# A change to a kernel

A Trainium2 kernel in raw Bass. Each change is traced through the code before it is run; then its result is given, and at the end why.

## The inputs

From the reference program:

~~~python
kernel_name = 'mk_gnn_resnorm_d1_gnn_r32_19520d'
_drawn_inputs = setup_inputs
def setup_inputs(seed: int=0):
    np.random.seed(seed)
    _w = jnp.asarray
    def _rec_inputs():
        import jax
        import jax.numpy as jnp
        _gk = jax.random.key(seed)
        x = -0.0008691 + 1 * jax.random.normal(jax.random.fold_in(_gk, 1), (3125, 64), jnp.float32)
        _s = jax.random.randint(jax.random.fold_in(_gk, 2), (25000,), 0, 3125, jnp.int32)
        _d = jax.random.randint(jax.random.fold_in(_gk, 3), (25000,), 0, 3125, jnp.int32)
        _loop = jnp.arange(3125, dtype=jnp.int32)
        src = jnp.concatenate([_s, _d, _loop])
        dst = jnp.concatenate([_d, _s, _loop])
        _o = jnp.argsort(dst, stable=True)
        src = src[_o]
        dst = dst[_o]
        edge_attr_8 = -0.000153872 + 1.00011 * jax.random.normal(jax.random.fold_in(_gk, 12), (53125, 8), jnp.float32)
        return (x, src, dst, edge_attr_8)
    x, src, dst, edge_attr_8 = _rec_inputs()
    def _L0_gnn_setup():
        import jax, jax.numpy as jnp
        import numpy as np
        N_NODES = 625
        N_EDGES = 31250
        C = 64
        H = 64
        N_BASIS = 8
        key = jax.random.key(seed)
        ks = jax.random.split(key, 10)
        def glorot(k, shape):
            fan_in, fan_out = (shape[0], shape[1])
            lim = np.sqrt(6.0 / (fan_in + fan_out)).astype(np.float32)
            return jax.random.uniform(k, shape, jnp.float32, -lim, lim)
        return {'p': jax.random.normal(ks[0], (N_NODES, C), jnp.float32), 'idx_i': jax.random.randint(ks[1], (N_EDGES,), 0, N_NODES), 'idx_j': jax.random.randint(ks[2], (N_EDGES,), 0, N_NODES), 'basis': jax.random.normal(ks[3], (N_EDGES, N_BASIS), jnp.float32), 'pp_W': glorot(ks[4], (C, C)), 'pp_b': jnp.zeros((C,), jnp.float32), 'pi_W1': glorot(ks[5], (2 * C, H)), 'pi_b1': jnp.zeros((H,), jnp.float32), 'pi_W2': glorot(ks[6], (H, H * N_BASIS)), 'ii_W': glorot(ks[7], (H, C)), 'ii_b': jnp.zeros((C,), jnp.float32)}
    _L0_gnn_all = _L0_gnn_setup()
    _L0_gnn_in = {k: v for k, v in _L0_gnn_all.items() if k in ('pp_W', 'pp_b', 'pi_W1', 'pi_b1', 'pi_W2', 'ii_W', 'ii_b')}
    del _L0_gnn_all
    return {'x': x, 'src': src, 'dst': dst, 'edge_attr_8': edge_attr_8, 'L0_gnn_pp_W': _L0_gnn_in['pp_W'], 'L0_gnn_pp_b': _L0_gnn_in['pp_b'], 'L0_gnn_pi_W1': _L0_gnn_in['pi_W1'], 'L0_gnn_pi_b1': _L0_gnn_in['pi_b1'], 'L0_gnn_pi_W2': _L0_gnn_in['pi_W2'], 'L0_gnn_ii_W': _L0_gnn_in['ii_W'], 'L0_gnn_ii_b': _L0_gnn_in['ii_b']}
def setup_inputs(seed=0):
    import zlib
    import numpy as np
    out = dict(_drawn_inputs(seed))
    spreads = {'L0_gnn_pp_b': (0.0, 0.1), 'L0_gnn_pi_b1': (0.0, 0.1), 'L0_gnn_ii_b': (0.0, 0.1)}
    factors = {}
    for name, (base, spread) in spreads.items():
        noise = np.random.default_rng([zlib.crc32(name.encode()), seed]).standard_normal(out[name].shape)
        drawn = base * np.exp(spread * noise) if base else spread * noise
        out[name] = jnp.asarray(drawn.astype(out[name].dtype))
    for name, factor in factors.items():
        out[name] = (out[name] * factor).astype(out[name].dtype)
    return out
~~~

## The kernel

This version passes the check below. Parts that the changes do not touch are left out, as marked.

~~~python
import concourse.bass as bass
from concourse import mybir
from contextlib import ExitStack
F32 = mybir.dt.float32
F16 = mybir.dt.float16
BF16 = mybir.dt.bfloat16
I32 = mybir.dt.int32
U32 = mybir.dt.uint32
ALU = mybir.AluOpType
ACT = mybir.ActivationFunctionType
AX = mybir.AxisListType
def gnn_residual_norm_kernel(nc, x, src, dst, basis, pp_w, pp_b, pi_w1, pi_b1, pi_w2, ii_w, ii_b, out):
    P = 128
    N, C = x.shape
# ... lines 15 to 27 stand in the diff
    assert HALF % 4 == 0 and SB_COLS <= 512
    BLK = -(-HALF // P)
    FULL = HALF // BLK
    HTAIL = (HALF - FULL * BLK, REST - FULL * BLK)
    USED = FULL + 1
    assert all(0 < n < BLK for n in HTAIL) and 96 <= FULL < P
    TABLE_CHUNKS = ((0, 8), (8, BLK))
# ... lines 35 to 42 stand in the diff
            return ctx.enter_context(nc.sbuf_tensor(name, shape, dt))
        def sem(name):
            return ctx.enter_context(nc.semaphore(name))
        bank = [ctx.enter_context(nc.psum_tensor(f"bank{i}", [P, 512], F32)) for i in range(8)]
# ... lines 47 to 53 stand in the diff
        w1_diag = sb("w1_diag", [P, 2, 2, H])
        b1_row = sb("b1_row", [P, 2, H])
        ppb_col = sb("ppb_col", [P, 1])
        w2_sb = sb("w2_sb", [H, H * NB])
        iib_row = sb("iib_row", [P, C])
        iiw_sb = sb("iiw_sb", [H, C])
        ident = sb("ident", [P, P])
        node_i = sb("node_i", [P, HALF], I32)
        node_row = sb("node_row", [P, HALF], F16)
        x_pairs = sb("x_pairs", [P, BLK, 2, C])
        x_turned = sb("x_turned", [P, BLK * USED])
        p1_turned = sb("p1_turned", [P, BLK * USED])
        ab_sb = sb("ab_sb", [P, 2, 2, BLK, H])
        ident16 = sb("ident16", [P, P], F16)
        w2_turned = sb("w2_turned", [H, NB, 2, H])
        v_f = sb("v_f", [P, NB * C])
        v_parts = sb("v_parts", [P, 2, NB * C], F16)
# ... lines 71 to 79 stand in the diff
        h_parts = sb("h_parts", [P, 2, TG, 2, H], F16)
        h_turned = sb("h_turned", [P, 2, TG, P], F16)
        prod = sb("prod", [P, 2, TG, NB + 1, C])
        z_sb = sb("z_sb", [P, 2, TG, C])
        msg = sb("msg", [P, 2, TG, C])
        split = sb("split", [P, 2, TG, 2, C], F16)
        parts = sb("parts", [P, 2, TG, 2, 2, C], F16)
        onehot = sb("onehot", [P, 2, TG, HALF], F16)
        agg = sb("agg", [P, USED * BLK])
        y = sb("y", [P, 2, BLK, C])
        sq = sb("sq", [P, 2, BLK, C])
        x_sum = sb("x_sum", [P, 2, BLK])
        xc = sb("xc", [P, 2, BLK, C])
        centre = sb("centre", [P, P])
        mean_of = sb("mean_of", [P, P])
        var = sb("var", [P, 2, BLK])
        std = sb("std", [P, 2, BLK])
        rstd = sb("rstd", [P, 2, BLK])
        eps = sb("eps", [P, 1])
        root_eps = sb("root_eps", [P, 1])
        s_index = sem("s_index")
        s_basis = sem("s_basis")
# ... lines 102 to 106 left out
        s_pre = sem("s_pre")
# ... lines 108 to 110 left out
        s_dve = sem("s_dve")
        s_pairs = sem("s_pairs")
        s_xt = sem("s_xt")
        s_xc = sem("s_xc")
        s_p1 = sem("s_p1")
        s_th = sem("s_th")
        s_a_ps = sem("s_a_ps")
        s_b_ps = sem("s_b_ps")
        s_a = sem("s_a")
        s_b = sem("s_b")
        s_w2t = sem("s_w2t")
# ... lines 122 to 128 stand in the diff
        h_added = sem("h_added")
        h_high = sem("h_high")
        h_ready = sem("h_ready")
        h_transposed = sem("h_transposed")
        h_copied = sem("h_copied")
        hv_ready = sem("hv_ready")
        act_products = sem("act_products")
        dve_products = sem("dve_products")
# ... lines 137 to 151 left out
        y_rstd = sem("y_rstd")
        normed = sem("normed")
        stored = sem("stored")
        block = ctx.enter_context(nc.Block())
        def by_partition(t):
            return [t[h * HALF:h * HALF + FULL * BLK, :].rearrange("(p j) c -> p j c", j=BLK) for h in range(2)]
        def last_nodes(t, h):
            lo = h * HALF + FULL * BLK
# ... lines 160 to 185 stand in the diff
                    sp.dma_start(whole[:, lo:hi, :], y[0:FULL, h, lo:hi, :]).then_inc(stored, 16)
                    if lo == 0:
                        sp.dma_start(last_nodes(out, h), y[FULL:USED, h, 0:HTAIL[h], :]).then_inc(stored, 16)
            sp.wait_ge(stored, 16 * (2 * len(CHUNKS) + 2))
        @block.gpsimd
        def _(pool):
            pool.memset(w_diag[:, :, :], 0.0)
            pool.memset(w1_diag[:, :, :, :], 0.0).then_inc(s_wclear, 1)
            pool.memset(ident[:, :], 0.0).then_inc(s_ident, 1)
# ... lines 195 to 222 stand in the diff
            step = [0]
            def chain(inst):
# ... lines 225 to 234 stand in the diff
            for lo, hi in CHUNKS:
# ... lines 236 to 255 stand in the diff
                          ).then_inc(s_w2c, 1)
            dve.wait_ge(s_v, 1)
            chain(v.tensor_copy(v_f[:, :], bank[5][:, :]))
            chain(v.tensor_copy(v_parts[:, 0, :], v_f[:, :]))
            v.tensor_tensor(v_parts[:, 1, :], v_f[:, :], v_parts[:, 0, :], ALU.subtract).then_inc(s_vc, 1)
            dve.wait_ge(s_iota, 1)
# ... lines 262 to 272 stand in the diff
                last = v.memset(mean_of[64 * h:64 * h + 64, C * h:C * h + C], 1.0 / C)
            chain(last)
            v.tensor_tensor(centre[:, :], ident[:, :], mean_of[:, :], ALU.subtract).then_inc(s_centre, 1)
            chain(v.tensor_reduce(x_sum[0:USED, :, :], x_sb[0:USED, :, :, :], axis=AX.X, op=ALU.add))
            chain(v.scalar_tensor_tensor(out=xc[0:USED, :, :, :].rearrange("p h j c -> p (h j) c"),
                                         in0=x_sum[0:USED, :, :].rearrange("p h j -> p (h j)").unsqueeze(2).to_broadcast([USED, 2 * BLK, C]),
# ... lines 279 to 293 stand in the diff
                v.tensor_copy(h_parts[:, slot, :, 0, :], h_sb[:, slot, :, :]).then_inc(h_high, 1)
                dve.wait_ge(h_high, g + 1)
                v.tensor_tensor(h_parts[:, slot, :, 1, :], h_sb[:, slot, :, :], h_parts[:, slot, :, 0, :],
                                ALU.subtract).then_inc(h_ready, 1)
            def sum_products(g, slot):
                if TA < TG:
                    dve.wait_ge(hv_ready, TG * (g + 1))
                for t in range(TA, TG):
                    v.tensor_tensor(prod[:, slot, t, 0:NB, :], hv_ps[t % 2][:, :].rearrange("p (b c) -> p b c", c=C),
                                    basis_g[:, slot, t, :].unsqueeze(2).to_broadcast([P, NB, C]),
                                    ALU.mult).then_inc(dve_products, 1)
                dve.wait_ge(act_products, TA * (g + 1))
                if TA < TG:
                    dve.wait_ge(dve_products, g + 1)
                v.tensor_reduce(z_sb[:, slot, :, :], prod[:, slot, :, :, :].rearrange("p t b c -> p t c b"),
                                axis=AX.X, op=ALU.add).then_inc(z_ready, 1)
            def one_hots(g, slot, first):
                v.tensor_copy(place_g[:, slot, :, :], place[:, bass.ds(TG * g, TG), :]).then_inc(placed, 1)
                dve.wait_ge(placed, g + 1)
                if not first:
                    dve.wait_ge(scattered, TG * (g - 1))
                for t in range(TG):
                    v.tensor_scalar(onehot[:, slot, t, :], node_row[:, :], place_g[:, slot, t, 0:1].bitcast(F32), None,
                                    ALU.is_equal).then_inc(onehot_ready, 1)
            def message_parts(g, slot):
                dve.wait_ge(activated, g + 1)
                v.tensor_tensor(split[:, slot, :, 1, :], msg[:, slot, :, :], split[:, slot, :, 0, :],
                                ALU.subtract).then_inc(rest_ready, 1)
                dve.wait_ge(rest_ready, g + 1)
                for part in range(2):
                    last = v.tensor_tensor(parts[:, slot, :, part, :, :].bitcast(I32),
                                           split[:, slot, :, part, :].bitcast(I32).unsqueeze(2).to_broadcast([P, TG, 2, C // 2]),
                                           place_g[:, slot, :, 1:3].unsqueeze(3).to_broadcast([P, TG, 2, C // 2]),
                                           ALU.bitwise_and)
                last.then_inc(parts_ready, 1)
# ... lines 329 to 354 stand in the diff
            for q, (lo, hi) in enumerate(CHUNKS):
                dve.wait_ge(agg_turned, q + 1)
                v.tensor_tensor(y[0:USED, :, lo:hi, :], xc[0:USED, :, lo:hi, :],
                                bank[4 + q][0:USED, 0:(hi - lo) * P].rearrange("p (j h c) -> p h j c", h=2, c=C),
                                ALU.add).then_inc(y_ready, 1)
            for q, (lo, hi) in enumerate(CHUNKS):
                dve.wait_ge(squared, q + 1)
                v.tensor_reduce(var[0:USED, :, lo:hi], sq[0:USED, :, lo:hi, :], axis=AX.X, op=ALU.add).then_inc(y_var, 1)
            for q, (lo, hi) in enumerate(CHUNKS):
                dve.wait_ge(y_std, q + 1)
                v.reciprocal(rstd[0:USED, :, lo:hi], std[0:USED, :, lo:hi]).then_inc(y_rstd, 1)
                dve.wait_ge(y_rstd, q + 1)
                v.tensor_tensor(y[0:USED, :, lo:hi, :], y[0:USED, :, lo:hi, :],
                                rstd[0:USED, :, lo:hi].unsqueeze(3).to_broadcast([USED, 2, hi - lo, C]),
                                ALU.mult).then_inc(normed, 1)
        @block.scalar
        def _(act):
            a = nc.scalar
            act.dma_start(x_sb[SPRAY:FULL, 1, :, :], second_x[SPRAY:FULL, :, :]).then_inc(s_x, 16)
            act.dma_start(x_sb[FULL:USED, 1, 0:HTAIL[1], :], last_nodes(x, 1)).then_inc(s_x, 16)
            act.dma_start(x_sb[FULL:USED, 1, HTAIL[1]:BLK, :], x[0:BLK - HTAIL[1], :].rearrange("(o j) c -> o j c", o=1)).then_inc(s_x, 16)
            act.wait_ge(s_wclear, 1)
            for h in range(2):
                part = slice(64 * h, 64 * h + 64)
                act.dma_start(w_diag[part, h, :], pp_w[:, :]).then_inc(s_w, 16)
                act.dma_start(ppb_col[part, :], pp_b.rearrange("(p o) -> p o", o=1)).then_inc(s_w, 16)
            for h in range(2):
                act.dma_start(w1_diag[64 * h:64 * h + 64, :, h, :], pi_w1.rearrange("(a k) c -> k a c", a=2)).then_inc(s_w1, 16)
            act.dma_start(b1_row[:, :, :], pi_b1.rearrange("(o h c) -> o h c", o=1, h=1).to_broadcast([P, 2, H])).then_inc(s_w1, 16)
            act.wait_ge(s_w, 16 * 4)
            for b, (lo, hi) in enumerate(CHUNKS):
                act.wait_ge(s_p1, b + 1)
                a.activation(p1_turned[:, lo * USED:hi * USED], bank[4 + b][:, 0:(hi - lo) * USED], ACT.Tanh,
# ... lines 388 to 399 stand in the diff
                a.activation(h_turned[:, slot, :, :], turn_ps[slot][:, 0:TG * P // 2].bitcast(F16).rearrange("p (t e) -> p t e", e=P),
                             ACT.Copy).then_inc(h_copied, 1)
            def products(g, slot, t):
                act.wait_ge(hv_ready, TG * g + t + 1)
                for b in range(NB):
                    last = a.activation(prod[:, slot, t, b, :], hv_ps[t % 2][:, b * C:(b + 1) * C], ACT.Copy,
                                        scale=basis_g[:, slot, t, b:b + 1])
                last.then_inc(act_products, 1)
            def messages(g, slot, first):
                act.wait_ge(z_ready, g + 1)
                if not first:
                    act.wait_ge(parts_ready, g - 1)
                a.activation(msg[:, slot, :, :], z_sb[:, slot, :, :], ACT.Tanh)
                a.activation(split[:, slot, :, 0, :], z_sb[:, slot, :, :], ACT.Tanh).then_inc(activated, 1)
            def group(g, slot, first_messages, back=True):
                copy_h(g, slot)
                for t in range(TA):
                    products(g, slot, t)
                    if t == 0 and back:
                        messages(g - 1, 1 - slot, first_messages)
# ... lines 420 to 426 stand in the diff
            a.activation(root_eps[:, :], eps[:, :], ACT.Sqrt)
            for b in (1, 3):
                act.wait_ge(sums_done, b + 1)
                a.activation(agg[:, b * SB_COLS:(b + 1) * SB_COLS], sums_ps[b][:, 0:SB_COLS], ACT.Copy).then_inc(agg_ready, 1)
            for q, (lo, hi) in enumerate(CHUNKS):
                act.wait_ge(y_ready, q + 1)
                a.activation(sq[0:USED, :, lo:hi, :], y[0:USED, :, lo:hi, :], ACT.Square).then_inc(squared, 1)
            for q, (lo, hi) in enumerate(CHUNKS):
                act.wait_ge(y_var, q + 1)
                a.activation(std[0:USED, :, lo:hi], var[0:USED, :, lo:hi], ACT.Sqrt, bias=eps[0:USED, 0:1],
                             scale=1.0 / C).then_inc(y_std, 1)
        @block.tensor
        def _(pe):
            m = nc.tensor
            pe.wait_ge(s_ident, 2)
            for j in range(BLK):
                if j % 4 == 0:
# ... lines 444 to 449 stand in the diff
            for b, (lo, hi) in enumerate(CHUNKS):
                pe.wait_ge(s_xc, b + 1)
                m.matmul(bank[4 + b][:, 0:(hi - lo) * USED], w_diag[:, :, :].rearrange("p h c -> p (h c)"),
                         x_turned[:, lo * USED:hi * USED], start=True, stop=True).then_inc(s_p1, 1)
            pe.wait_ge(s_w1, 16 * 3)
# ... lines 455 to 468 stand in the diff
            last.then_inc(s_w2t, 1)
            pe.wait_ge(s_w2c, 1)
            for b in range(NB):
                last = m.matmul(bank[5][:, b * C:(b + 1) * C], w2_turned[:, b, :, :].rearrange("j d k -> j (d k)"),
                                iiw_sb[:, :], start=True, stop=True)
            last.then_inc(s_v, 1)
            for b in range(4):
                m.matmul(sums_ps[b][:, 0:SB_COLS], zeros[:, 0:P], zeros[:, 0:SB_COLS], start=True, stop=False,
                         skip_group_check=True)
            pe.wait_ge(s_vc, 1)
            def transpose_h(g, slot):
                pe.wait_ge(h_ready, g + 1)
                for t in range(TG):
                    last = m.transpose(turn_ps[slot][:, t * P // 2:(t + 1) * P // 2].bitcast(F16),
                                       h_parts[:, slot, t, :, :].rearrange("p a k -> p (a k)"), ident16[:, :])
                last.then_inc(h_transposed, 1)
            def times_v(g, slot, t, first):
                if t == 0:
                    pe.wait_ge(h_copied, g + 1)
                if TA == TG:
                    if not (first and t < 2):
                        pe.wait_ge(act_products, TG * g + t - 1)
                elif t >= 2:
                    pe.wait_ge(act_products, TA * g + t - 1)
                elif not first and t == 0:
                    pe.wait_ge(act_products, TA * g)
                elif not first:
                    pe.wait_ge(dve_products, g)
                for part in range(2):
                    last = m.matmul(hv_ps[t % 2][:, :], h_turned[:, slot, t, :], v_parts[:, part, :],
                                    start=(part == 0), stop=(part == 1))
                last.then_inc(hv_ready, 1)
            def scatter_tile(g, slot, t, close=False):
                if t == 0:
                    pe.wait_ge(parts_ready, g + 1)
                pe.wait_ge(onehot_ready, TG * g + t + 1)
                for part, b in [(p, b) for b in range(4) for p in range(2)] if close else [(p, b) for p in range(2) for b in range(4)]:
                    last = m.matmul(sums_ps[b][:, 0:SB_COLS],
                                    parts[:, slot, t, part, :, :].rearrange("p h c -> p (h c)"),
                                    onehot[:, slot, t, b * SB_COLS:(b + 1) * SB_COLS],
                                    start=False, stop=close and part == 1, skip_group_check=True)
                    if close and part == 1:
# ... lines 511 to 529 stand in the diff
            pe.wait_ge(agg_ready, 4)
            pe.wait_ge(z_ready, GROUPS)
            pe.wait_ge(s_centre, 1)
            agg_by_block = agg[:, :].rearrange("p (n j) -> p j n", j=BLK)
            for j in range(BLK):
                last = m.matmul(bank[4 + j // 4][0:USED, (j % 4) * P:(j % 4 + 1) * P], agg_by_block[:, j, :],
                                centre[:, :], start=True, stop=True)
                if j % 4 == 3 or j == BLK - 1:
                    last.then_inc(agg_turned, 1)
_INS = ['x', 'src', 'dst', 'edge_attr_8', 'L0_gnn_pp_W', 'L0_gnn_pp_b', 'L0_gnn_pi_W1', 'L0_gnn_pi_b1',
        'L0_gnn_pi_W2', 'L0_gnn_ii_W', 'L0_gnn_ii_b']
def kernel(**inputs):
# ... lines 542 to 547 left out
    for name in _INS:
        a = _np.ascontiguousarray(inputs[name])
        arrays[f"in_{name}_dram"] = a
        args.append(nc.dram_tensor(f"in_{name}_dram", a.shape, _mybir.dt.from_np(a.dtype), kind="ExternalInput").ap())
    shape = inputs['x'].shape
    args.append(nc.dram_tensor("out_0_dram", tuple(shape), _mybir.dt.float32, kind="ExternalOutput").ap())
# ... lines 554 to 556 left out
~~~

## The check

Each version is built for the chip and then run in the instruction-level simulator with its race detector on. The run must end, and the outputs must be finite and agree with the reference within bounds. A version can fail by a data race, a semaphore race, a deadlock, NaN or inf, wrong values, a read of memory that it has not written, or a refusal by the build. The simulator fills memory that was never written with NaN and refuses most reads of bytes that still belong to an earlier tile. The race detector takes semaphore waits and drains, with what follows from them, as order. Queue order serves between TensorE's matmuls and transposes, except in the row-tile case below; on another engine it does not order a compute instruction's write after an earlier compute instruction's read, whatever the distance. It also counts as data races, when nothing orders them, two engines on one PSUM bank and 32-partition quadrant, reads included; two matmuls from different row tiles of one tiling mode into one bank and quadrant; and two Pool instructions in which different Q7 cores both read or both write the same 16 partitions, the cores being counted from each operand's start partition. A wait on an engine's compute instruction covers its earlier compute instructions. Most reads of SBUF or PSUM bytes last written under another tensor's name are refused, padding included.

## Change 1, to the kernel above

~~~diff
--- before.py
+++ after.py
@@ -15,13 +15,16 @@
     E = src.shape[0]
     NB = basis.shape[1]
     H = ii_w.shape[0]
-    EPP = E // P
-    TAIL = E - P * EPP
     TG = 4
     TA = 3
-    TILES = EPP + 1
-    GROUPS = TILES // TG
-    assert TILES % (2 * TG) == 0 and TAIL <= P and C == H == 64
+    TP = 2 * TG
+    EP = P * TP
+    PAIRS = -(-E // EP)
+    GROUPS = 2 * PAIRS
+    TILES = GROUPS * TG
+    LAST = E - (PAIRS - 1) * EP
+    LFULL, LREST = LAST // TP, LAST % TP
+    assert PAIRS >= 4 and LFULL and LREST and C == H == 64
     HALF = (N + 1) // 2 + 1
     REST = N - HALF
     SB_COLS = HALF // 4
@@ -35,8 +38,9 @@
     assert max(HTAIL) <= 8 and REST // BLK == FULL
     SPRAY = FULL // 16 * 16
     CHUNKS = [(lo, min(lo + 4, BLK)) for lo in range(0, BLK, 4)]
+    b_parts_table = nc.dram_tensor("b_parts_table", (N + P, 2 * H), F16, kind="Internal").ap()
     a_table = nc.dram_tensor("a_table", (N, H), F32, kind="Internal").ap()
-    b_table = nc.dram_tensor("b_table", (N, H), F32, kind="Internal").ap()
+    b_table = nc.dram_tensor("b_table", (N + 1, H), F32, kind="Internal").ap()
     ctx = ExitStack()
     with ctx:
         def sb(name, shape, dt=F32):
@@ -47,7 +51,11 @@
         sums_ps = bank[0:4]
         hv_ps = bank[4:6]
         turn_ps = bank[6:8]
-        index = sb("index", [P, 2, TILES], I32)
+        BASE = 256
+        WIN = TG * P // 2
+        index = sb("index", [P, 3, TILES], I32)
+        edge_i = sb("edge_i", [P, TILES], I32)
+        lane_i = sb("lane_i", [P, 1], I32)
         basis_sb = sb("basis_sb", [P, TILES, NB])
         x_sb = sb("x_sb", [P, 2, BLK, C])
         w_diag = sb("w_diag", [P, 2, C])
@@ -71,9 +79,24 @@
         zeros = sb("zeros", [P, 512], BF16)
         src_f = sb("src_f", [P, TILES])
         upper = sb("upper", [P, TILES])
+        valid = sb("valid", [P, TILES])
+        dst_f = sb("dst_f", [P, TILES])
+        base_row = sb("base_row", [1, PAIRS])
+        beyond = sb("beyond", [P, TILES])
+        inside = sb("inside", [P, TILES])
+        outside = sb("outside", [P, TILES])
+        from_n = sb("from_n", [P, TILES])
+        outside_n = sb("outside_n", [P, GROUPS])
+        flags = sb("flags", [1, GROUPS], I32)
+        ones = sb("ones", [P, P])
+        b_parts = sb("b_parts", [P, 2, BLK, 2, H], F16)
         place = sb("place", [P, TILES, 3], I32)
         stage = sb("stage", [P, 2, 2, TG], I32)
-        rows = sb("rows", [P, 2, 2, TG, H])
+        rows = sb("rows", [P, 2, TG, H])
+        win_dst = sb("win_dst", [P, EP], I32)
+        win_node = sb("win_node", [P, 1])
+        win_hot = sb("win_hot", [P, TP, P], F16)
+        win_rows = sb("win_rows", [P, 2, H], F16)
         basis_g = sb("basis_g", [P, 2, TG, NB])
         place_g = sb("place_g", [P, 2, TG, 3], I32)
         h_sb = sb("h_sb", [P, 2, TG, H])
@@ -122,7 +145,21 @@
         s_w2c = sem("s_w2c")
         s_v = sem("s_v")
         s_vc = sem("s_vc")
-        s_tables = [sem("s_a_table"), sem("s_b_table")]
+        s_a_table = sem("s_a_table")
+        s_b_table = sem("s_b_table")
+        s_b_parts = sem("s_b_parts")
+        s_b_parts_table = sem("s_b_parts_table")
+        s_zeros = sem("s_zeros")
+        s_edge_i = sem("s_edge_i")
+        s_base = sem("s_base")
+        s_outside = sem("s_outside")
+        s_flags = sem("s_flags")
+        fetched = sem("fetched")
+        win_dst_loaded = sem("win_dst_loaded")
+        win_rows_loaded = sem("win_rows_loaded")
+        win_node_set = sem("win_node_set")
+        win_hot_ready = sem("win_hot_ready")
+        windowed = sem("windowed")
         staged = sem("staged")
         pool_turns = sem("pool_turns")
         gathered = [sem("gathered0"), sem("gathered1")]
@@ -160,26 +197,60 @@
             return t[lo:lo + HTAIL[h], :].rearrange("(o j) c -> o j c", o=1)
         first_x = x[0:USED * BLK, :].rearrange("(p j) c -> p j c", j=BLK)
         second_x = by_partition(x)[1]
-        def write_table(eng, table, i, h, ready):
+        def write_table(eng, table, rows_of, h, ready, done):
             for lo, hi in TABLE_CHUNKS:
                 eng.wait_ge(ready, (hi + 3) // 4)
-                eng.dma_start(by_partition(table)[h][:, lo:hi, :], ab_sb[0:FULL, i, h, lo:hi, :]).then_inc(s_tables[i], 16)
+                eng.dma_start(by_partition(table)[h][:, lo:hi, :], rows_of[0:FULL, h, lo:hi, :]).then_inc(done, 16)
                 if lo == 0:
-                    eng.dma_start(last_nodes(table, h), ab_sb[FULL:USED, i, h, 0:HTAIL[h], :]).then_inc(s_tables[i], 16)
+                    eng.dma_start(last_nodes(table, h), rows_of[FULL:USED, h, 0:HTAIL[h], :]).then_inc(done, 16)
         N_TABLE = 16 * 2 * (len(TABLE_CHUNKS) + 1)
+        b_parts_rows = b_parts[:, :, :, :, :].rearrange("p h j a k -> p h j (a k)")
         @block.sync
         def _(sp):
             sp.dma_start(x_sb[0:SPRAY, 0, :, :], first_x[0:SPRAY, :, :]).then_inc(s_x, 16)
             sp.dma_start(x_sb[0:SPRAY, 1, :, :], second_x[0:SPRAY, :, :]).then_inc(s_x, 16)
             sp.dma_start(x_sb[SPRAY:USED, 0, :, :], first_x[SPRAY:USED, :, :]).then_inc(s_x, 16)
             sp.wait_ge(s_pre, 1)
-            for i, v in enumerate((src, dst)):
-                sp.dma_start(index[:, i, 0:EPP], v[0:P * EPP].rearrange("(p t) -> p t", t=EPP)).then_inc(s_index, 16)
-                sp.dma_start(index[0:TAIL, i, EPP:TILES], v[P * EPP:E].rearrange("(p t) -> p t", t=1)).then_inc(s_index, 16)
-            write_table(sp, a_table, 0, 0, s_a)
-            write_table(sp, b_table, 1, 0, s_b)
-            sp.dma_start(basis_sb[:, 0:EPP, :], basis[0:P * EPP, :].rearrange("(p t) b -> p t b", t=EPP)).then_inc(s_basis, 16)
-            sp.dma_start(basis_sb[0:TAIL, EPP, :], basis[P * EPP:E, :]).then_inc(s_basis, 16)
+            whole = (PAIRS - 1) * EP
+            for i, v in ((2, dst), (0, src)):
+                sp.dma_start(index[:, i, 0:TILES - TP].rearrange("p (q t) -> p q t", t=TP),
+                             v[0:whole].rearrange("(q p t) -> p q t", p=P, t=TP)).then_inc(s_index, 16)
+                sp.dma_start(index[0:LFULL, i, TILES - TP:TILES],
+                             v[whole:E - LREST].rearrange("(p t) -> p t", t=TP)).then_inc(s_index, 16)
+                sp.dma_start(index[LFULL:LFULL + 1, i, TILES - TP:TILES - TP + LREST],
+                             v[E - LREST:E].rearrange("(p t) -> p t", p=1)).then_inc(s_index, 16)
+            def load_dst(i, n):
+                sp.dma_start(win_dst[:, 0:n], dst[bass.ds(i * EP, n)].rearrange("(o e) -> o e", o=1).to_broadcast([P, n])
+                             ).then_inc(win_dst_loaded, 16)
+            def load_rows(i):
+                first = sp.value_load(index[0:1, 2, bass.ds(TP * i, 1)], min_val=0, max_val=N - 1)
+                sp.dma_start(win_rows[:, :, :].rearrange("p a k -> p (a k)"), b_parts_table[bass.ds(first, P), :]
+                             ).then_inc(win_rows_loaded, 16)
+            load_dst(0, EP)
+            write_table(sp, a_table, ab_sb[:, 0], 0, s_a, s_a_table)
+            for h in range(2):
+                write_table(sp, b_parts_table, b_parts_rows, h, s_b_parts, s_b_parts_table)
+            sp.wait_ge(s_zeros, 1)
+            sp.dma_start(b_parts_table[N:N + P, :], zeros[:, 0:2 * H].bitcast(F16)).then_inc(s_b_parts_table, 16)
+            sp.dma_start(b_table[N:N + 1, :], zeros[0:1, 0:2 * H].bitcast(F32)).then_inc(s_b_table, 16)
+            sp.dma_start(basis_sb[:, 0:TILES - TP, :].rearrange("p (q t) b -> p q (t b)", t=TP),
+                         basis[0:whole, :].rearrange("(q p t) b -> p q (t b)", p=P, t=TP)).then_inc(s_basis, 16)
+            sp.dma_start(basis_sb[0:LFULL, TILES - TP:TILES, :],
+                         basis[whole:E - LREST, :].rearrange("(p t) b -> p t b", t=TP)).then_inc(s_basis, 16)
+            sp.dma_start(basis_sb[LFULL:LFULL + 1, TILES - TP:TILES - TP + LREST, :],
+                         basis[E - LREST:E, :].rearrange("(p t) b -> p t b", p=1)).then_inc(s_basis, 16)
+            sp.wait_ge(s_index, 16 * 6)
+            sp.wait_ge(s_b_parts_table, N_TABLE + 16)
+            load_rows(0)
+            write_table(sp, b_table, ab_sb[:, 1], 0, s_b, s_b_table)
+            def load_window(i, n):
+                sp.wait_ge(win_hot_ready, i)
+                load_dst(i, n)
+                sp.wait_ge(windowed, 2 * i)
+                load_rows(i)
+            with sp.Fori(1, PAIRS - 1) as i:
+                load_window(i, EP)
+            load_window(PAIRS - 1, LAST)
             for q, (lo, hi) in enumerate(CHUNKS):
                 sp.wait_ge(normed, q + 1)
                 for h, whole in enumerate(by_partition(out)):
@@ -195,28 +266,38 @@
             pool.wait_ge(s_ident, 1)
             pool.affine_select(out=ident[:, :], in_=ident[:, :], compare_op=ALU.not_equal, fill=1.0,
                                base=0, pattern=[[-1, P]], channel_multiplier=1).then_inc(s_ident, 1)
+            pool.iota(edge_i[:, :].rearrange("p (q t) -> p q t", t=TP), pattern=[[EP, PAIRS], [1, TP]], base=0,
+                      channel_multiplier=TP).then_inc(s_edge_i, 1)
+            pool.iota(lane_i[:, :], pattern=[[0, 1]], base=0, channel_multiplier=1).then_inc(s_edge_i, 1)
             pool.iota(node_i[:, :], pattern=[[1, HALF]], base=0, channel_multiplier=0).then_inc(s_iota, 1)
-            def fetch(slot, i):
+            def fetch(slot, i, done, **how):
                 for t in range(TG):
                     pool.indirect_dma_start(
-                        rows[:, slot, i, t, :], None, (a_table, b_table)[i][:, :],
-                        bass.IndirectOffsetOnAxis(stage[:, slot, i, t:t + 1].bitcast(U32), 0)
-                    ).then_inc(gathered[slot], 16)
-            def gather(g, slot):
+                        rows[:, slot, t, :], None, (a_table, b_table)[i][:, :],
+                        bass.IndirectOffsetOnAxis(stage[:, slot, i, t:t + 1].bitcast(U32), 0), **how
+                    ).then_inc(done, 16)
+            def gather(g, slot, first):
                 pool.wait_ge(staged, g + 1)
-                pool.wait_ge(h_added, g - 1)
+                if not first:
+                    pool.wait_ge(h_added, g - 1)
                 pool.sem_inc(pool_turns, 1)
-                fetch(slot, 0)
-                fetch(slot, 1)
-            for i in range(2):
-                pool.wait_ge(s_tables[i], N_TABLE)
-                for g in range(2):
-                    if i == 0:
-                        pool.wait_ge(staged, g + 1)
-                    fetch(g, i)
-            with pool.Fori(1, GROUPS // 2) as i:
-                gather(2 * i, 0)
-                gather(2 * i + 1, 1)
+                outside_here = pool.value_load(flags[0:1, bass.ds(g, 1)], min_val=0, max_val=P * TG)
+                with pool.If(outside_here > 0):
+                    fetch(slot, 0, fetched)
+                    pool.wait_ge(fetched, TG * 16 * (g + 1))
+                    pool.sem_inc(pool_turns, 1)
+                    fetch(slot, 1, gathered[slot], compute_op=ALU.add)
+                with pool.Else():
+                    fetch(slot, 0, gathered[slot])
+                    pool.sem_inc(fetched, TG * 16)
+            pool.wait_ge(s_flags, 1)
+            pool.wait_ge(s_a_table, N_TABLE)
+            pool.wait_ge(s_b_table, N_TABLE + 16)
+            gather(0, 0, True)
+            gather(1, 1, True)
+            with pool.Fori(1, PAIRS) as i:
+                gather(2 * i, 0, False)
+                gather(2 * i + 1, 1, False)
         @block.vector
         def _(dve):
             v = nc.vector
@@ -225,10 +306,10 @@
                 step[0] += 1
                 inst.then_inc(s_dve, 1)
                 dve.wait_ge(s_dve, step[0])
-            v.memset(index[:, :, EPP:TILES], 0)
-            v.memset(basis_sb[:, EPP, :], 0.0).then_inc(s_pre, 1)
-            v.memset(place[:, EPP:TILES, :], 0)
-            v.memset(zeros[:, :], 0.0)
+            v.memset(index[:, :, TILES - TP:TILES], 0)
+            v.memset(basis_sb[:, TILES - TP:TILES, :], 0.0).then_inc(s_pre, 1)
+            v.memset(zeros[:, :], 0.0).then_inc(s_zeros, 1)
+            v.memset(ones[:, :], 1.0)
             v.memset(eps[:, :], 1e-5)
             v.memset(agg[:, HALF:USED * BLK], 0.0)
             dve.wait_ge(s_x, 16 * 6)
@@ -236,20 +317,51 @@
                 v.tensor_copy(x_pairs[0:USED, lo:hi, :, :].rearrange("p j h c -> p h j c"), x_sb[0:USED, :, lo:hi, :]).then_inc(s_pairs, 1)
             dve.wait_ge(s_ident, 2)
             v.tensor_copy(ident16[:, :], ident[:, :])
-            def stage_index(g, slot):
-                v.tensor_copy(stage[:, slot, :, :], index[:, :, bass.ds(TG * g, TG)]).then_inc(staged, 1)
-            dve.wait_ge(s_index, 16 * 4)
-            stage_index(0, 0)
-            stage_index(1, 1)
+            dve.wait_ge(s_index, 16 * 6)
+            v.tensor_copy(base_row[:, :], index[0:1, 2, 0:TILES:TP]).then_inc(s_base, 1)
+            chain(v.tensor_copy(dst_f[:, :], index[:, 2, :]))
             for b, (lo, hi) in enumerate(CHUNKS):
                 dve.wait_ge(s_xt, b + 1)
                 v.tensor_copy(x_turned[:, lo * USED:hi * USED], bank[b][:, 0:(hi - lo) * USED]).then_inc(s_xc, 1)
+            dve.wait_ge(s_edge_i, 2)
+            v.tensor_scalar(valid[:, :], edge_i[:, :], float(E), None, ALU.is_lt)
+            chain(v.tensor_tensor(beyond[:, :].rearrange("p (q t) -> p q t", t=TP),
+                                  dst_f[:, :].rearrange("p (q t) -> p q t", t=TP),
+                                  bank[3][:, BASE:BASE + PAIRS].unsqueeze(2).to_broadcast([P, PAIRS, TP]), ALU.subtract))
+            chain(v.tensor_scalar(inside[:, :], beyond[:, :], 0.0, None, ALU.is_ge))
+            chain(v.scalar_tensor_tensor(out=inside[:, :], in0=beyond[:, :], scalar=float(P), in1=inside[:, :],
+                                         op0=ALU.is_lt, op1=ALU.mult))
+            v.tensor_scalar(from_n[:, :], dst_f[:, :], -1.0, float(N), ALU.mult, ALU.add)
+            chain(v.tensor_scalar(outside[:, :], inside[:, :], -1.0, 1.0, ALU.mult, ALU.add))
+            chain(v.tensor_tensor(outside[:, :], outside[:, :], valid[:, :], ALU.mult))
+            v.tensor_reduce(outside_n[:, :], outside[:, :].rearrange("p (g t) -> p g t", t=TG), axis=AX.X,
+                            op=ALU.add).then_inc(s_outside, 1)
+            chain(v.tensor_tensor(from_n[:, :], from_n[:, :], inside[:, :], ALU.mult))
+            chain(v.tensor_tensor(index[:, 1, :], from_n[:, :], dst_f[:, :], ALU.add))
+            def stage_index(g, slot):
+                v.tensor_copy(stage[:, slot, :, :], index[:, 0:2, bass.ds(TG * g, TG)]).then_inc(staged, 1)
+            stage_index(0, 0)
+            stage_index(1, 1)
+            def window_one_hot(i, first):
+                dve.wait_ge(win_dst_loaded, 16 * (i + 1))
+                if not first:
+                    dve.wait_ge(windowed, 2 * i)
+                v.tensor_tensor(win_node[:, :], win_dst[:, 0:1], lane_i[:, :], ALU.add).then_inc(win_node_set, 1)
+                dve.wait_ge(win_node_set, i + 1)
+                v.tensor_scalar(win_hot[:, :, :], win_dst[:, :].rearrange("n (p t) -> n t p", t=TP), win_node[:, 0:1], None,
+                                ALU.is_equal).then_inc(win_hot_ready, 1)
+            window_one_hot(0, True)
             dve.wait_ge(s_w1, 16 * 3)
             for q, (lo, hi) in enumerate(CHUNKS):
                 dve.wait_ge(s_a_ps, q + 1)
                 v.tensor_tensor(ab_sb[0:USED, 0, :, lo:hi, :],
                                 bank[q][0:USED, 0:(hi - lo) * P].rearrange("p (j h c) -> p h j c", h=2, c=H),
                                 b1_row[0:USED, :, :].unsqueeze(2).to_broadcast([USED, 2, hi - lo, H]), ALU.add).then_inc(s_a, 1)
+            v.tensor_copy(flags[:, :], bank[3][0:1, BASE:BASE + GROUPS]).then_inc(s_flags, 1)
+            for q, (lo, hi) in enumerate(CHUNKS):
+                dve.wait_ge(s_b, q + 1)
+                v.tensor_tensor(b_parts[0:USED, :, lo:hi, 1, :], ab_sb[0:USED, 1, :, lo:hi, :], b_parts[0:USED, :, lo:hi, 0, :],
+                                ALU.subtract).then_inc(s_b_parts, 1)
             dve.wait_ge(s_w2t, 1)
             v.tensor_copy(w2_turned[:, :, :, :],
                           bank[4][0:H, :].rearrange("j (b k) -> j b k", k=H).unsqueeze(2).to_broadcast([H, NB, 2, H])
@@ -262,11 +374,11 @@
             v.tensor_copy(node_row[:, :], node_i[:, :])
             chain(v.tensor_copy(src_f[:, :], index[:, 0, :]))
             chain(v.tensor_scalar(upper[:, :], src_f[:, :], float(HALF), None, ALU.is_ge))
-            for rows_of, cols in ((slice(0, P), slice(0, EPP)), (slice(0, TAIL), slice(EPP, TILES))):
-                v.scalar_tensor_tensor(out=place[rows_of, cols, 0].bitcast(F32), in0=upper[rows_of, cols], scalar=-float(HALF),
-                                       in1=src_f[rows_of, cols], op0=ALU.mult, op1=ALU.add)
-                v.tensor_scalar(place[rows_of, cols, 1], upper[rows_of, cols], -1.0, None, ALU.add)
-                last = v.tensor_scalar(place[rows_of, cols, 2], upper[rows_of, cols], -1.0, None, ALU.mult)
+            v.scalar_tensor_tensor(out=place[:, :, 0].bitcast(F32), in0=upper[:, :], scalar=-float(HALF), in1=src_f[:, :],
+                                   op0=ALU.mult, op1=ALU.add)
+            v.scalar_tensor_tensor(out=place[:, :, 1], in0=upper[:, :], scalar=-1.0, in1=valid[:, :], op0=ALU.add, op1=ALU.mult)
+            last = v.scalar_tensor_tensor(out=place[:, :, 2], in0=upper[:, :], scalar=-1.0, in1=valid[:, :],
+                                          op0=ALU.mult, op1=ALU.mult)
             chain(last)
             chain(v.memset(mean_of[:, :], 0.0))
             for h in range(2):
@@ -279,15 +391,17 @@
                                          scalar=-1.0 / C, in1=x_sb[0:USED, :, :, :].rearrange("p h j c -> p (h j) c"),
                                          op0=ALU.mult, op1=ALU.add))
             chain(v.tensor_scalar(xc[0:USED, :, :, :], xc[0:USED, :, :, :], 2.0, None, ALU.mult))
-            dve.wait_ge(s_basis, 16 * 2)
+            dve.wait_ge(s_basis, 16 * 3)
             dve.wait_ge(s_iib, 16)
             chain(v.tensor_copy(prod[:, :, :, NB, :].rearrange("p s t c -> p (s t) c"),
                                 iib_row[:, :].unsqueeze(1).to_broadcast([P, 2 * TG, C])))
             def take_h(g, pair, slot, stage_next):
-                dve.wait_ge(gathered[slot], 2 * TG * 16 * (pair + 1))
+                dve.wait_ge(gathered[slot], TG * 16 * (pair + 1))
                 if stage_next:
                     stage_index(g + 2, slot)
-                v.tensor_tensor(h_sb[:, slot, :, :], rows[:, slot, 0, :, :], rows[:, slot, 1, :, :],
+                dve.wait_ge(windowed, g + 1)
+                v.tensor_tensor(h_sb[:, slot, :, :], rows[:, slot, :, :],
+                                turn_ps[slot][:, WIN:WIN + TG * H].rearrange("p (t k) -> p t k", k=H),
                                 ALU.add).then_inc(h_added, 1)
                 v.tensor_copy(basis_g[:, slot, :, :], basis_sb[:, bass.ds(TG * g, TG), :])
                 dve.wait_ge(h_added, g + 1)
@@ -329,26 +443,22 @@
             def scatter_operands(g, slot, first):
                 one_hots(g, slot, first)
                 message_parts(g, slot)
+            def group(g, pair, slot, first, more=True):
+                take_h(g, pair, slot, more)
+                if slot == 1 and more:
+                    window_one_hot(pair + 1, False)
+                sum_products(g - 1, 1 - slot)
+                scatter_operands(g - 1, 1 - slot, first)
             take_h(0, 0, 0, True)
             for g in (1, 2, 3):
-                take_h(g, g // 2, g % 2, True)
-                sum_products(g - 1, 1 - g % 2)
-                scatter_operands(g - 1, 1 - g % 2, g < 3)
-            with dve.Fori(2, GROUPS // 2 - 1) as i:
+                group(g, g // 2, g % 2, g < 3)
+            with dve.Fori(2, PAIRS - 1) as i:
                 for slot in range(2):
-                    take_h(2 * i + slot, i, slot, True)
-                    sum_products(2 * i + slot - 1, 1 - slot)
-                    scatter_operands(2 * i + slot - 1, 1 - slot, False)
-            take_h(GROUPS - 2, GROUPS // 2 - 1, 0, False)
-            sum_products(GROUPS - 3, 1)
-            scatter_operands(GROUPS - 3, 1, False)
-            one_hots(GROUPS - 2, 0, False)
-            take_h(GROUPS - 1, GROUPS // 2 - 1, 1, False)
-            sum_products(GROUPS - 2, 0)
-            message_parts(GROUPS - 2, 0)
-            one_hots(GROUPS - 1, 1, False)
+                    group(2 * i + slot, i, slot, False)
+            for g in (GROUPS - 2, GROUPS - 1):
+                group(g, PAIRS - 1, g % 2, False, more=False)
             sum_products(GROUPS - 1, 1)
-            message_parts(GROUPS - 1, 1)
+            scatter_operands(GROUPS - 1, 1, False)
             for b in (0, 2):
                 dve.wait_ge(sums_done, b + 1)
                 v.tensor_copy(agg[:, b * SB_COLS:(b + 1) * SB_COLS], sums_ps[b][:, 0:SB_COLS]).then_inc(agg_ready, 1)
@@ -388,12 +498,13 @@
                              bias=ppb_col[:, 0:1]).then_inc(s_th, 1)
             act.dma_start(iiw_sb[:, :], ii_w[:, :]).then_inc(s_w2, 16)
             act.dma_start(w2_sb[:, :], pi_w2[:, :]).then_inc(s_w2, 16)
-            write_table(act, a_table, 0, 1, s_a)
+            write_table(act, a_table, ab_sb[:, 0], 1, s_a, s_a_table)
             for q, (lo, hi) in enumerate(CHUNKS):
                 act.wait_ge(s_b_ps, q + 1)
-                a.activation(ab_sb[0:USED, 1, :, lo:hi, :], bank[4 + q][0:USED, 0:(hi - lo) * P].rearrange("p (j h c) -> p h j c", h=2, c=H),
-                             ACT.Copy).then_inc(s_b, 1)
-            write_table(act, b_table, 1, 1, s_b)
+                b_ps = bank[4 + q][0:USED, 0:(hi - lo) * P].rearrange("p (j h c) -> p h j c", h=2, c=H)
+                a.activation(ab_sb[0:USED, 1, :, lo:hi, :], b_ps, ACT.Copy)
+                a.activation(b_parts[0:USED, :, lo:hi, 0, :], b_ps, ACT.Copy).then_inc(s_b, 1)
+            write_table(act, b_table, ab_sb[:, 1], 1, s_b, s_b_table)
             act.dma_start(iib_row[:, :], ii_b.rearrange("(o c) -> o c", o=1).to_broadcast([P, C])).then_inc(s_iib, 16)
             def copy_h(g, slot):
                 act.wait_ge(h_transposed, g + 1)
@@ -420,7 +531,7 @@
             group(0, 0, True, back=False)
             for g in (1, 2, 3):
                 group(g, g % 2, g < 3)
-            with act.Fori(2, GROUPS // 2) as i:
+            with act.Fori(2, PAIRS) as i:
                 for slot in range(2):
                     group(2 * i + slot, slot, False)
             messages(GROUPS - 1, 1, False)
@@ -444,6 +555,9 @@
                     pe.wait_ge(s_pairs, j // 4 + 1)
                 last = m.transpose(bank[j // 4][:, (j % 4) * USED:(j % 4 + 1) * USED],
                                    x_pairs[0:USED, j, :, :].rearrange("p h c -> p (h c)"), ident[0:USED, 0:USED])
+                if j == BLK - 1:
+                    pe.wait_ge(s_base, 1)
+                    last = m.matmul(bank[3][:, BASE:BASE + PAIRS], ones[0:1, :], base_row[:, :], start=True, stop=True)
                 if j % 4 == 3 or j == BLK - 1:
                     last.then_inc(s_xt, 1)
             pe.wait_ge(s_w, 16 * 4)
@@ -455,14 +569,19 @@
             for i, ready in enumerate((s_a_ps, s_b_ps)):
                 for j in range(BLK):
                     pe.wait_ge(s_th, j // 4 + 1 if i == 0 else len(CHUNKS))
+                    if i == 0 and j == BLK - 1:
+                        pe.wait_ge(s_outside, 1)
                     last = m.matmul(bank[4 * i + j // 4][0:USED, (j % 4) * P:(j % 4 + 1) * P],
                                     p1_turned[:, j * USED:(j + 1) * USED],
                                     w1_diag[:, i, :, :].rearrange("p h c -> p (h c)"), start=True, stop=True)
+                    if i == 0 and j == BLK - 1:
+                        last = m.matmul(bank[3][0:1, BASE:BASE + GROUPS], ones[:, 0:1], outside_n[:, :], start=True, stop=True)
                     if j % 4 == 3 or j == BLK - 1:
                         last.then_inc(ready, 1)
             pe.wait_ge(s_w2, 16 * 2)
             pe.wait_ge(s_a, len(CHUNKS))
             pe.wait_ge(s_b, len(CHUNKS))
+            pe.wait_ge(s_flags, 1)
             w2_b = w2_sb[:, :].rearrange("k (j b) -> k b j", b=NB)
             for b in range(NB):
                 last = m.transpose(bank[4][0:H, b * H:(b + 1) * H], w2_b[:, b, :], ident[0:H, 0:H])
@@ -511,19 +630,32 @@
                         last.then_inc(sums_done, 1)
                 if not close:
                     last.then_inc(scattered, 1)
-            def group(g, slot, first=False, back=True):
+            def window_rows(g, pair, slot):
+                pe.wait_ge(win_hot_ready, pair + 1)
+                pe.wait_ge(win_rows_loaded, 16 * (pair + 1))
+                for t in range(TG):
+                    for part in range(2):
+                        last = m.matmul(turn_ps[slot][:, WIN + t * H:WIN + (t + 1) * H], win_hot[:, TG * slot + t, :],
+                                        win_rows[:, part, :], start=(part == 0), stop=(part == 1))
+                last.then_inc(windowed, 1)
+            def group(g, pair, slot, first=False, back=True, more=True):
                 transpose_h(g, slot)
                 for t in range(TG):
                     if back and t != 1:
                         scatter_tile(g - 2, slot, max(t - 1, 0))
                     times_v(g, slot, t, first)
+                    if t == 1 and more:
+                        window_rows(g + 1, pair + slot, 1 - slot)
                 if back:
                     scatter_tile(g - 2, slot, TG - 1)
+            window_rows(0, 0, 0)
             for g in range(4):
-                group(g, g % 2, first=g == 0, back=g >= 2)
-            with pe.Fori(2, GROUPS // 2) as i:
+                group(g, g // 2, g % 2, first=g == 0, back=g >= 2)
+            with pe.Fori(2, PAIRS - 1) as i:
                 for slot in range(2):
-                    group(2 * i + slot, slot)
+                    group(2 * i + slot, i, slot)
+            for g in (GROUPS - 2, GROUPS - 1):
+                group(g, PAIRS - 1, g % 2, more=g < GROUPS - 1)
             for g in range(GROUPS - 2, GROUPS):
                 for t in range(TG):
                     scatter_tile(g, g % 2, t, close=(g, t) == (GROUPS - 1, TG - 1))
~~~

### Trace

1. The diff, hunk by hunk.
- Shapes: TP=8, EP=1024, PAIRS=52, GROUPS=104, TILES=416, LAST=901, LFULL=112, LREST=5.
- DRAM: adds `b_parts_table` [3253,128]; `b_table` gains row N.
- SBUF: `index` gets three planes; adds `win_*`, `flags`, the masks and `b_parts`; `rows` is halved.
- Semaphores: tables split up; adds `fetched`, `windowed`, `win_*`, `s_base`, `s_outside`, `s_flags` and others.
- SP: new edge layout, tables, and a window loop over `win_dst` and `win_rows`.
- Pool: two iotas; a gather with a branch on `flags`.
- Vector: inside/outside masks, `window_one_hot`, `take_h` reading PSUM, a regrouped tail.
- Scalar: a second copy to `b_parts`.
- PE: two small matmuls in bank 3, and `window_rows` in banks 6 and 7.

2. Do the edge loads cover the right cells? 51*1024=52224 go as whole pairs, 112*8=896 as whole rows, and 5 remain: 53125. That is six DMAs, matching `dve.wait_ge(s_index, 16 * 6)`. The last eight columns are memset first, and `s_pre` orders that before the loads. Basis has three DMAs and waits for 16*3. All cells are written.

3. Space. With N=3125: HALF=1564, BLK=13, FULL=120, USED=121. The printed tensors of the earlier version sum to 180208 bytes per partition; onehot is 25024, prod 18432, basis_sb 13312, ab_sb 13312. Added: index 1664, seven [P,416] arrays 11648, outside_n, flags and base_row 1040, ones 512, b_parts 6656, win_dst 4096, win_hot 2048, win_rows 256, two scalars 8; rows loses 2048. That gives 206088 against about 212800 usable, about 6700 free.

4. Bank 3 in the prologue. Transpose j=12 fills columns 0–120; the base matmul fills 256–307 after `s_base`, which also covers the `ones` memset. Vector waits for `s_xt` 4 before reading either. Can PE overwrite while Vector reads the bases? The next bank 3 write is A-matmul j=12, behind `pe.wait_ge(s_outside, 1)`, and that increment follows the chained base read. The flags matmul fills 256–359; Vector reads them after `s_a_ps` 4, and PE reaches the clearing `sums_ps` matmuls only after `s_flags`. Each start clears written-bits, not data, as the Trainium skill's PSUM page states, so neighbours survive.

5. A cycle in the prologue? `s_base` needs only the index loads. `s_outside` needs `s_xt` 4 and the Pool iotas, neither of which needs a later Vector step. `window_one_hot(0)` needs only `load_dst(0)`, which SP issues before its table waits. `s_b_parts` needs `s_b` from Scalar, whose A-table waits are met by Vector's preceding `s_a`. SP's basis load comes after that, and Vector waits for `s_basis` later still. The order runs through.

6. Table counts. A: three DMAs per half, 96. b_parts: six on SP plus zero rows, 112, matching `N_TABLE + 16`. b_table: 96+16. Rows are 1560+4 and 1560+1, all of 3125. A window start of at most 3124 reads through row 3251 of 3253. Row N of b_table is written with zeros.

7. Mask values. `beyond` in 0..127 gives inside=1; index plane 1 becomes dst+(N-dst)=N there, else dst. The intermediate reads sit behind `chain`, and `valid` and `from_n` are covered by later chained waits. Tail edges have valid=0, so they are not counted outside, and place columns 1 and 2 become 0, which masks parts. Stale `win_dst` columns 901–1023 in the last pair hold earlier written dst values, so their rows stay finite and masked.

8. Window arithmetic. `win_hot[n,t,p]` compares dst[p*8+t] with base+n. The matmul for tile TG*slot+t gives partition p the row of its edge. Basis and index use column q*8+t, the same edge. High and low F16 parts add up in one start/stop pair per 64-column slice, so no other open group is cleared.

9. Window buffers over trips. Pair 0: loads and one-hot need no reuse wait. Pair 1: SP waits for `win_hot_ready` 1, reloads win_dst, then waits for `windowed` 2 before win_rows; Vector waits for `windowed` 2 before win_node and win_hot, and PE's wait on `win_hot_ready` carries the old node read into that order. Middle pair 50 wants 50 and 100. Pair 51 comes from the static call, after `window_one_hot(51)` in Vector trip i=50. Each DMA semaphore has one load in flight.

10. Banks 6 and 7. In group g PE writes the window of g+1 into the other slot's bank, columns 256–511. Old readers: Scalar's `copy_h(g-1)`, closed by `h_copied` at `times_v(g-1,0)`; Vector's window read of g-1, closed by `h_ready`. The transpose of g+1 starts after `h_ready` g+2, which follows Vector's read of that window. Could Vector read while PE writes the same bank? Its `dve.wait_ge(windowed, g + 1)` follows the last window matmul.

11. Does that new wait close a cycle? `take_h(g+1)` wants window g+1, issued after `times_v(g,1)`. That wants dve_products g, from `sum_products(g-1)`, ahead of `take_h(g+1)` on Vector. At an odd g the next pair's one-hot is also issued before sum_products and needs `windowed` g+1, already met by take_h(g). At the end, PE group 102 makes window 103 and group 103 makes none; Vector's last one_hots wants scattered 408, reached in PE group 103. No cycle.

12. Gather. Group g waits for `h_added` g-1, so rows and stage of g-2 are free. If outside: A lands at `fetched` 64(g+1), then B accumulates onto it, as the Trainium skill's DMA page requires for accumulating DMAs. Else: A alone, and `fetched` is advanced by 64. Either way gathered rises 64 per group, matching `TG * 16 * (pair + 1)`. Could a later group's DMA meet the fetched wait? None is issued until Pool passes it. Flags are read after `s_flags`. Sorted dst with about 17 edges per node spans about 60 nodes per pair, so the second branch should dominate.

13. Operand legality. `take_h` has one PSUM input; accumulation is issued from Pool; DMA touches no PSUM. Scalar reads bank 4+q twice, and its increment covers both reads before PE reuses them.

14. Weighing: no failure is found. The riskiest new access is the window in the bank shared with the transposes, closed by `dve.wait_ge(windowed, g + 1)` and PE's `h_ready` and `h_copied` waits. Remaining doubt lies in builder acceptance of the branch and the accumulating gather. The forecast is a pass.

Verdict before the run: it passes the check (chance of passing: 77 in 100).

### Result

The version passed the check.

## Why change 1 passed

A near version failed with a data race:

~~~text
PsumBankConflict: PSUM bank conflict (core 0): PE WRITE(bank3) and the earlier DVE READ(bank3) both use PSUM bank 3, partitions 0-31, and nothing orders them: the earlier instruction is DVE instruction #19 and engine PE is only synchronized with DVE instructions through #17.
Prior Instruction I-464 : DVE TensorTensor out=[dt.float32@beyond_set:[[416, 128], [1, 416]]] in=[dt.float32@dst_f_set:[[416, 128], [1, 416]], dt.float32@bank3_set+256:[[512, 128], [1, 52], [0, 8]]] op=AluOpType.subtract  update:S[s_dve]++1
[cut]
~~~

From that version to this one:

~~~diff
--- before.py
+++ after.py
@@ -570,9 +570,10 @@
                 for j in range(BLK):
                     pe.wait_ge(s_th, j // 4 + 1 if i == 0 else len(CHUNKS))
+                    if i == 0 and j == BLK - 1:
+                        pe.wait_ge(s_outside, 1)
                     last = m.matmul(bank[4 * i + j // 4][0:USED, (j % 4) * P:(j % 4 + 1) * P],
                                     p1_turned[:, j * USED:(j + 1) * USED],
                                     w1_diag[:, i, :, :].rearrange("p h c -> p (h c)"), start=True, stop=True)
                     if i == 0 and j == BLK - 1:
-                        pe.wait_ge(s_outside, 1)
                         last = m.matmul(bank[3][0:1, BASE:BASE + GROUPS], ones[:, 0:1], outside_n[:, :], start=True, stop=True)
                     if j % 4 == 3 or j == BLK - 1:
~~~

The tightest spot is bank 3. Vector's `beyond` subtract reads the bases at `bank[3][:, BASE:BASE + PAIRS]`, columns 256 to 307, and PE's A-matmul for `j == BLK - 1` (j = 12) then writes columns 0 to 127 of the same bank. The columns are disjoint, but the check's rule, and the PSUM page's, goes by bank and 32-partition quadrant.

Here `pe.wait_ge(s_outside, 1)` stands ahead of that matmul. `s_outside` is raised by Vector's `outside_n` reduce, issued after the subtract, whose `chain` has already waited for it. So the read is over before PE writes.

The near version put the same wait after the A-matmul and before the flags matmul. Its message names the subtract, DVE #19, and a PE write of bank 3 ordered only through DVE #17. The PE instruction is not named in what is shown, but the moved wait changes the order of the A-matmul alone, since the flags matmul stands behind it in both versions. Without that wait, the latest Vector instruction that the A-matmul is ordered after is the last `x_turned` copy: PE itself has waited for `s_xc` 4, and `s_th` reaches back through `s_p1` to the same copy. After that copy Vector issues `valid` and then the subtract, which fits #17 and #19.

On a chip. No chip run of this version is shown, and a pass in the simulator leaves that open.

The trace in hindsight. The forecast was right. Step 4 decided it: it names A-matmul j=12 as the next bank 3 write and closes it with `s_outside`. Step 14 ranks the bank 6 and 7 window as riskier; that is closed as well.

Step 5, "`s_base` needs only the index loads": Vector first waits for `s_x` 96 and `s_ident` 2. "`window_one_hot(0)` needs only `load_dst(0)`": it also reads `lane_i`, behind `s_edge_i` 2. No cycle follows.

Step 9, "after `window_one_hot(51)`": the order is the reverse. SP's `load_dst(51)` waits for `win_hot_ready` 51, and `window_one_hot(51)` waits for `win_dst_loaded` 16*52.

The recounted space total, 206088, holds. The pass settles the doubt over the branch and the accumulating gather for the build.

To carry over. When a small matmul result is parked in unused columns of a PSUM bank, check that every later PE write to that bank and quadrant, in any columns, waits for the other engine's read; a wait placed one matmul too late leaves the first write unordered.
